# A change to a kernel

A Trainium2 kernel in Tile for eight cores. Each change is traced through the code before it is run; then its result is given, and at the end why.

## The inputs

From the reference program:

~~~python
kernel_name = 'mk_xattn_seq_d1_seqx_r2_9a43aa'
~~~

The reference program's inputs, by name, type and shape, before any split over the cores:

~~~text
x: bfloat16 [8, 512, 1024]
ctx_2048: bfloat16 [8, 512, 1024]
mask_Bx1xSxS2_ff0: bfloat16 [8, 1, 512, 512]
L0_xattn_Wq: bfloat16 [1024, 1024]
L0_xattn_bq: bfloat16 [1024]
L0_xattn_Wk: bfloat16 [1024, 256]
L0_xattn_bk: bfloat16 [256]
L0_xattn_Wv: bfloat16 [1024, 256]
L0_xattn_bv: bfloat16 [256]
L0_xattn_Wo: bfloat16 [1024, 1024]
L0_xattn_bo: bfloat16 [1024]
L0_xattn_gamma: bfloat16 [1024]
L0_xattn_beta: bfloat16 [1024]
~~~

## The kernel

This version passes the check below.

~~~python
import concourse.bass as bass
import concourse.tile as tile
from concourse import mybir
from concourse.libnrt import (
    PhysicalAddress,
    get_dma_mask_from_physical,
    logical_to_physical_core_id,
)
from concourse.masks import make_identity
from contextlib import ExitStack
F32 = mybir.dt.float32
I32 = mybir.dt.int32
BF16 = mybir.dt.bfloat16
ACT = mybir.ActivationFunctionType
ALU = mybir.AluOpType
AX = mybir.AxisListType
ENG = mybir.EngineType
CORES = ("core_a", "core_b", "hbm")
def input_shard_spec():
    return {
        "x": (CORES, None, None),
        "ctx_2048": (CORES, None, None),
        "mask_Bx1xSxS2_ff0": (CORES, None, None, None),
    }
def kernel(tc, ins, outs):
    nc = tc.nc
    out = outs[0]
    x = ins["x"]
    ctx = ins["ctx_2048"]
    mask = ins["mask_Bx1xSxS2_ff0"]
    Wq, bq = ins["L0_xattn_Wq"], ins["L0_xattn_bq"]
    Wk, bk = ins["L0_xattn_Wk"], ins["L0_xattn_bk"]
    Wv, bv = ins["L0_xattn_Wv"], ins["L0_xattn_bv"]
    Wo, bo = ins["L0_xattn_Wo"], ins["L0_xattn_bo"]
    gamma, beta = ins["L0_xattn_gamma"], ins["L0_xattn_beta"]
    SCALE = 1.0 / (32.0 ** 0.5)
    EPS = 1e-6
    outer, es = ExitStack(), ExitStack()
    P1 = outer.enter_context(tc.sbuf_pool(name="persist", bufs=1))
    with es:
        WK = es.enter_context(tc.sbuf_pool(name="work", bufs=2))
        PT = es.enter_context(tc.sbuf_pool(name="ptp", bufs=10))
        PS_S = es.enter_context(tc.psum_pool(name="ps_s", bufs=3))
        PS_M = es.enter_context(tc.psum_pool(name="ps_m", bufs=2))
        xT = P1.tile([128, 8, 512], BF16, name="xT")
        cT = P1.tile([128, 8, 512], BF16, name="cT")
        wq = P1.tile([128, 8, 1024], BF16, name="wq")
        wk = P1.tile([128, 8, 256], BF16, name="wk")
        wv = P1.tile([128, 8, 256], BF16, name="wv")
        wo = P1.tile([128, 8, 1024], BF16, name="wo")
        qT = P1.tile([128, 8, 512], BF16, name="qT")
        kT = P1.tile([128, 2, 512], BF16, name="kT")
        v1 = P1.tile([128, 4, 8, 33], BF16, name="v1")
        em = P1.tile([128, 4, 512], BF16, name="em")
        xr = P1.tile([128, 4, 1024], BF16, name="xr")
        brow = P1.tile([10, 128], BF16, name="brow")
        bqk = P1.tile([128, 10], F32, name="bqk")
        bqt, bkt = bqk[:, 0:8], bqk[:, 8:10]
        bvb = P1.tile([128, 256], BF16, name="bvb")
        bob = P1.tile([128, 1024], BF16, name="bob")
        gab = P1.tile([128, 1024], BF16, name="gab")
        beb = P1.tile([128, 1024], BF16, name="beb")
        ident = P1.tile([128, 128], BF16, name="ident")
        recip = P1.tile([128, 4, 32], F32, name="recip")
        nhalf = P1.tile([128, 1], F32, name="nhalf")
        arena = P1.tile([128, 28, 1024], BF16, name="arena")
        wqr = arena[:, 0:8, :]
        mk = arena[:, 8:10, :].rearrange("p a n -> p (a n)").rearrange("p (c l) -> p c l", c=4)
        cnt = P1.tile([128, 3], F32, name="cnt")
        csum = P1.tile([128, 1], F32, name="csum")
        good1 = P1.tile([128, 128], F32, name="good1")
        good = P1.tile([128, 129], BF16, name="good")
        mine = P1.tile([128, 1], F32, name="mine")
        every = P1.tile([16, 8, 1], F32, name="every")
        ones = P1.tile([128, 128], BF16, name="ones")
        bads = P1.tile([16, 1], F32, name="bads")
        badi = P1.tile([16, 1], I32, name="badi")
        zm = arena[:, 10:12, :].rearrange("p a n -> p (a n)").rearrange("p (c l) -> p c l", c=4)
        zero = P1.tile([128, 256], BF16, name="zero")
        nc.vector.memset(ones[:], 1.0)
        nc.vector.memset(zero[:], 0.0)
        nc.vector.memset(nhalf[:], -0.5)
        nc.vector.memset(v1[:, :, :, 32:33], 1.0)
        def wview(W, c0, c1, b0=0, b1=8):
            return W[b0 * 128:b1 * 128, c0:c1].rearrange("(b p) n -> p b n", p=128)
        nc.sync.dma_start_transpose(out=cT[:, :, 0:128], in_=ctx[0, 0:128])
        nc.scalar.dma_start(out=wk[:], in_=wview(Wk, 0, 256))
        nc.sync.dma_start_transpose(out=cT[:, :, 128:256], in_=ctx[0, 128:256])
        nc.gpsimd.dma_start(out=brow[8:10, :], in_=bk.rearrange("(a r) -> a r", a=2))
        for a in range(2):
            nc.gpsimd.dma_start(
                out=brow[a * 4:a * 4 + 4, :].rearrange("j (g d) -> j g d", g=4),
                in_=bq[a * 512:(a + 1) * 512].rearrange("(g j d) -> j g d", g=4, j=4))
        nc.sync.dma_start_transpose(out=cT[:, :, 256:512], in_=ctx[0, 256:512])
        nc.sync.dma_start(out=wv[:], in_=wview(Wv, 0, 256))
        nc.sync.dma_start(out=bvb[:], in_=bv[:].partition_broadcast(128))
        nc.sync.dma_start(out=wqr[:, 0:4, 0:512], in_=wview(Wq, 0, 512, 0, 4))
        nc.sync.dma_start(out=wqr[:, 4:8, 0:512], in_=wview(Wq, 0, 512, 4, 8))
        nc.sync.dma_start_transpose(out=xT[:, :, 0:128], in_=x[0, 0:128])
        nc.sync.dma_start_transpose(out=xT[:, :, 128:256], in_=x[0, 128:256])
        nc.sync.dma_start_transpose(out=mk, in_=mask[0, 0])
        nc.sync.dma_start(out=wqr[:, :, 512:1024], in_=wview(Wq, 512, 1024))
        nc.sync.dma_start_transpose(out=xT[:, :, 256:512], in_=x[0, 256:512])
        nc.sync.dma_start(out=xr[:], in_=x[0].rearrange("(c p) n -> p c n", p=128))
        nc.sync.dma_start(out=bob[:], in_=bo[:].partition_broadcast(128))
        nc.sync.dma_start(out=wo[:], in_=wview(Wo, 0, 1024))
        nc.sync.dma_start(out=gab[:], in_=gamma[:].partition_broadcast(128))
        nc.sync.dma_start(out=beb[:], in_=beta[:].partition_broadcast(128))
        make_identity(nc, ident[:])
        bank = ["m"]
        def misc(dt=F32, n=512):
            if bank[0] == "s":
                return PS_S.tile([128, 2 * n], dt, name="spt", tag="sp")[:, 0:n]
            return PS_M.tile([128, n], dt, name="misc", tag="misc")
        bps = []
        def bias_t():
            bps.append(misc(BF16, 1024))
            nc.tensor.transpose(bps[0][:, 0:10], brow[:], ident[0:10, 0:10])
        def bias_c():
            nc.vector.tensor_copy(out=bqk[:], in_=bps[0][:, 0:10])
        def mask_exp():
            nc.scalar.activation(em[:].rearrange("p c l -> p (c l)"), mk.rearrange("p c l -> p (c l)"), ACT.Exp)
        def perm_q(a, b2, engs):
            B = slice(b2 * 4, b2 * 4 + 4)
            src = wqr[:, B, a * 512:(a + 1) * 512].rearrange("p b (g j d) -> p b g j d", g=4, j=4)
            dst = wq[:, B, a * 512:(a + 1) * 512].rearrange("p b (j g d) -> p b g j d", g=4, j=4)
            for j in range(4):
                if engs[j] == "act":
                    nc.scalar.copy(dst[:, :, :, j, :], src[:, :, :, j, :])
                else:
                    eng = nc.vector if engs[j] == "dve" else nc.gpsimd
                    eng.tensor_copy(out=dst[:, :, :, j, :], in_=src[:, :, :, j, :])
        def evict_bias(dst, src, b, eng):
            if eng == "act":
                nc.scalar.activation(dst, src, ACT.Identity, bias=b, scale=1.0)
            else:
                nc.vector.tensor_scalar(out=dst, in0=src, scalar1=b, scalar2=None, op0=ALU.add)
        kps = {}
        def proj_k(a, c0, c1):
            kps[a, c0] = ps = misc()
            for b in range(8):
                nc.tensor.matmul(ps[:, 0:c1 - c0], wk[:, b, a * 128:(a + 1) * 128], cT[:, b, c0:c1],
                                 start=b == 0, stop=b == 7)
        def evict_k(a, c0, c1):
            nc.vector.tensor_scalar(out=kT[:, a, c0:c1], in0=kps[a, c0][:, 0:c1 - c0],
                                    scalar1=bkt[:, a:a + 1], scalar2=None, op0=ALU.add)
        qps = {}
        def proj_q(lc, a, j):
            L = slice(lc * 128, (lc + 1) * 128)
            if j == 0:
                qps[lc, a] = misc()
            for b in range(8):
                nc.tensor.matmul(qps[lc, a][:, j * 128:(j + 1) * 128],
                                 wq[:, b, a * 512 + j * 128:a * 512 + (j + 1) * 128], xT[:, b, L],
                                 start=b == 0, stop=b == 7)
        def evict_q(lc, a):
            L = slice(lc * 128, (lc + 1) * 128)
            nc.vector.tensor_tensor(out=qT[:, a * 4:a * 4 + 4, L],
                                    in0=qps[lc, a][:].rearrange("p (j l) -> p j l", j=4),
                                    in1=bqt[:, a * 4:a * 4 + 4].unsqueeze(2).to_broadcast([128, 4, 128]),
                                    op=ALU.add)
        vps = {}
        def proj_v(c):
            vps[c] = ps = misc()
            for b in range(8):
                nc.tensor.matmul(ps[:, 0:256], cT[:, b, c * 128:(c + 1) * 128], wv[:, b, :], start=b == 0, stop=b == 7)
        def evict_v(c):
            nc.vector.tensor_tensor(out=v1[:, c, :, 0:32], in0=vps[c][:, 0:256].rearrange("p (g d) -> p g d", d=32),
                                    in1=bvb[:].rearrange("p (g d) -> p g d", d=32), op=ALU.add)
        pts = {}
        sps = {}
        def burst(k):
            lc, a, c = bursts[k]
            L = slice(lc * 128, (lc + 1) * 128)
            pts[lc, a, c] = PT.tile([128, 4, 512], BF16, name="pt", tag="pt")
            for g in range(4):
                if g % 2 == 0:
                    sps[k, g // 2] = sp = PS_S.tile([128, 1024], F32, name="sp", tag="sp")
                r = slice(32 * g, 32 * g + 32)
                nc.tensor.matmul(sp[:, g % 2 * 512:g % 2 * 512 + 512], kT[r, a, c * 128:(c + 1) * 128],
                                 qT[r, a * 4:a * 4 + 4, L], start=True, stop=True)
        def expo(k, g):
            nc.scalar.activation(pts[bursts[k]][:, 2 * g:2 * g + 2, :].rearrange("p g n -> p (g n)"), sps[k, g][:],
                                 ACT.Exp, scale=SCALE)
        def mult(k, eng, g0=0, g1=4):
            lc, a, c = bursts[k]
            L = slice(lc * 128, (lc + 1) * 128)
            v = pts[lc, a, c][:, g0:g1, :].rearrange("p g (j l) -> p (g j) l", j=4)
            e = em[:, c, L].unsqueeze(1).to_broadcast([128, 4 * (g1 - g0), 128])
            eng.tensor_tensor(out=v, in0=v, in1=e, op=ALU.mult)
        os_, pvs = {}, {}
        def pv(lc, a, gp, half):
            if half == 0:
                pvs[lc, a, gp] = misc()
            ps = pvs[lc, a, gp]
            g = gp * 2 + half
            for j in range(4):
                hh = half * 4 + j
                for c in range(4):
                    nc.tensor.matmul(ps[:, hh * 33:hh * 33 + 33],
                                     pts[lc, a, c][:, g, j * 128:(j + 1) * 128], v1[:, c, a * 4 + g, :],
                                     start=c == 0, stop=c == 3)
        def pv_last(gp, c0, c1):
            if c0 == 0:
                pvs[3, 1, gp] = misc()
            for hh in range(8):
                g, j = gp * 2 + hh // 4, hh % 4
                for c in range(c0, c1):
                    nc.tensor.matmul(pvs[3, 1, gp][:, hh * 33:hh * 33 + 33],
                                     pts[3, 1, c][:, g, j * 128:(j + 1) * 128], v1[:, c, 4 + g, :],
                                     start=c == 0 and hh == 0, stop=c == 3 and hh == 7)
        def otr_last(gp):
            tps[3, 1, gp] = tp = misc(BF16, 1024)
            for b in range(2):
                nc.tensor.transpose(tp[:, b * 128:(b + 1) * 128],
                                    os_[3][:, 512 + (gp * 2 + b) * 128:512 + (gp * 2 + b + 1) * 128], ident[:])
        def evict_t_last(gp):
            if 3 not in oTs:
                oTs[3] = WK.tile([128, 8, 128], BF16, name="oT", tag="oT")
            nc.vector.tensor_copy(out=oTs[3][:, 4 + gp * 2:6 + gp * 2, :].rearrange("p b l -> p (b l)"),
                                  in_=tps[3, 1, gp][:, 0:256])
        def resid_last(n):
            ops[3, n] = misc()
            nc.tensor.matmul(ops[3, n][:], ident[:], xr[:, 3, n * 512:(n + 1) * 512], start=True, stop=False)
        def stat_last(n):
            if 3 not in sts:
                sts[3] = WK.tile([128, 2, 6], F32, name="st", tag="st")
            nc.vector.bn_stats(out=sts[3][:, n, :], in_=ops[3, n][:])
        def center_last(n):
            N = slice(n * 512, (n + 1) * 512)
            if n == 0:
                yos[3] = WK.tile([128, 1024], BF16, name="yo", tag="yo")
                ys[3] = WK.tile([128, 1024], BF16, name="y", tag="y")
            nc.vector.scalar_tensor_tensor(out=ys[3][:, N], in0=ops[3, n][:], scalar=mvs[3][:, 0:1], in1=gab[:, N],
                                           op0=ALU.subtract, op1=ALU.mult)
        def affine_last(n):
            N = slice(n * 512, (n + 1) * 512)
            nc.vector.scalar_tensor_tensor(out=yos[3][:, N], in0=ys[3][:, N], scalar=rss[3][:], in1=beb[:, N],
                                           op0=ALU.mult, op1=ALU.add)
        def filler():
            nc.tensor.matmul(misc()[:, 0:256], zero[:, 0:128], zero[:], start=True, stop=True)
        def evict_o(lc, a, gp):
            if lc not in os_:
                os_[lc] = WK.tile([128, 1024], BF16, name="o", tag="o")
            h0 = a * 16 + gp * 8
            pvv = pvs[lc, a, gp][:, 0:264].rearrange("p (h e) -> p h e", e=33)
            nc.vector.reciprocal(recip[:, lc, h0:h0 + 8], pvv[:, :, 32])
            nc.vector.tensor_tensor(out=os_[lc][:, h0 * 32:(h0 + 8) * 32].rearrange("p (h d) -> p h d", d=32),
                                    in0=pvv[:, :, 0:32],
                                    in1=recip[:, lc, h0:h0 + 8].unsqueeze(2).to_broadcast([128, 8, 32]),
                                    op=ALU.mult)
        oTs, ys, sts, tps = {}, {}, {}, {}
        def otr(lc, a):
            tps[lc, a] = tp = misc(BF16, 1024)
            for b in range(4):
                nc.tensor.transpose(tp[:, b * 128:(b + 1) * 128],
                                    os_[lc][:, a * 512 + b * 128:a * 512 + (b + 1) * 128], ident[:])
        def evict_t(lc, a):
            if lc not in oTs:
                oTs[lc] = WK.tile([128, 8, 128], BF16, name="oT", tag="oT")
            nc.vector.tensor_copy(out=oTs[lc][:, a * 4:a * 4 + 4, :].rearrange("p b l -> p (b l)"),
                                  in_=tps[lc, a][:, 0:512])
        ops = {}
        def oproj(lc, n, b0):
            N = slice(n * 512, (n + 1) * 512)
            if b0 == 0 and lc < 3:
                ops[lc, n] = misc()
            for b in range(b0, b0 + 2):
                nc.tensor.matmul(ops[lc, n][:], oTs[lc][:, b, :], wo[:, b, N], start=b == 0 and lc < 3, stop=b == 7)
        def resid(lc, n):
            N = slice(n * 512, (n + 1) * 512)
            if lc not in ys:
                ys[lc] = WK.tile([128, 1024], BF16, name="y", tag="y")
                sts[lc] = WK.tile([128, 2, 6], F32, name="st", tag="st")
            nc.vector.tensor_tensor(out=ys[lc][:, N], in0=ops[lc, n][:], in1=xr[:, lc, N], op=ALU.add)
        def stat(lc, n):
            nc.vector.bn_stats(out=sts[lc][:, n, :], in_=ys[lc][:, n * 512:(n + 1) * 512])
        mvs, ves, rss, yos = {}, {}, {}, {}
        def aggr(lc):
            mvs[lc] = WK.tile([128, 2], F32, name="mv", tag="mv")
            ves[lc] = WK.tile([128, 1], F32, name="ve", tag="ve")
            nc.vector.bn_aggr(out=mvs[lc][:], in_=sts[lc][:].rearrange("p a b -> p (a b)"))
            nc.vector.tensor_scalar(out=ves[lc][:], in0=mvs[lc][:, 1:2], scalar1=EPS, scalar2=None, op0=ALU.add)
        def rstd(lc):
            rss[lc] = WK.tile([128, 1], F32, name="rs", tag="rs")
            nc.gpsimd.tensor_tensor(out=rss[lc][:], in0=ves[lc][:], in1=nhalf[:], op=ALU.pow)
        def norm(lc):
            yos[lc] = WK.tile([128, 1024], BF16, name="yo", tag="yo")
            nc.vector.tensor_scalar(out=yos[lc][:], in0=ys[lc][:], scalar1=mvs[lc][:, 0:1], scalar2=rss[lc][:],
                                    op0=ALU.subtract, op1=ALU.mult)
        def scale_g(lc, eng):
            eng.tensor_tensor(out=yos[lc][:], in0=yos[lc][:], in1=gab[:], op=ALU.mult)
        def shift_b(lc, eng):
            eng.tensor_tensor(out=yos[lc][:], in0=yos[lc][:], in1=beb[:], op=ALU.add)
        def guard_m(i):
            op0, lim = [(ALU.is_gt, -200.0), (ALU.is_lt, -80.0), (ALU.is_gt, 16.0)][i]
            nc.vector.tensor_scalar(out=zm, in0=mk, scalar1=lim, scalar2=0.0, op0=op0, op1=ALU.add,
                                    accum_out=cnt[:, i:i + 1])
        def guard_mc():
            nc.vector.tensor_reduce(out=csum[:], in_=cnt[:], op=ALU.add, axis=AX.X)
            nc.vector.tensor_scalar(out=good[:, 128:129], in0=csum[:], scalar1=2048.0, scalar2=None, op0=ALU.is_equal)
        def guard_r(h0, h1):
            r = recip[:].rearrange("p c h -> p (c h)")[:, h0:h1]
            nc.vector.tensor_scalar(out=good1[:, h0:h1], in0=r, scalar1=2.0 ** -60, scalar2=None, op0=ALU.is_ge)
            nc.vector.scalar_tensor_tensor(out=good[:, h0:h1], in0=r, scalar=2.0 ** 60, in1=good1[:, h0:h1],
                                           op0=ALU.is_le, op1=ALU.mult)
        gps = []
        def guard_mm():
            gps.append(misc())
            nc.tensor.matmul(gps[0][:, 0:129], ones[:], good[:], start=True, stop=True)
        def guard_sum():
            nc.vector.tensor_reduce(out=mine[:], in_=gps[0][:, 0:129], op=ALU.add, axis=AX.X)
        def guard_send():
            cc = coll["cc"]
            cc.remote_dma_broadcast_einops(every[:], mine[0:16, :], remote_sem=cc.sems[5], repeat="R p f -> S p R f")
        def guard_all():
            coll["cc"].wait_inc(coll["cc"].sems[5], 16, acquire=[every[:]])
            nc.gpsimd.tensor_tensor(out=bads[:], in0=every[:, 0, :], in1=every[:, 1, :], op=ALU.add)
            for r in range(2, 8):
                nc.gpsimd.tensor_tensor(out=bads[:], in0=bads[:], in1=every[:, r, :], op=ALU.add)
            nc.gpsimd.tensor_scalar(out=badi[:], in0=bads[:], scalar1=-1.0, scalar2=8.0 * 128 * 129, op0=ALU.mult,
                                    op1=ALU.add)
        coll = {}
        def send(lc):
            yo = yos[lc]
            cc = coll["cc"]
            R = slice(lc * 128, (lc + 1) * 128)
            parts = [(lc, 0, 1024)] if lc < 3 else [(3, 0, 512), (4, 512, 1024)]
            for arm in tc.SwitchCoreId([ENG.Pool, ENG.SP], n=256):
                rank = arm.logical % 8
                root = logical_to_physical_core_id(arm.logical - rank, arm.node_id_4, trn_type="TRN2")
                if rank != 0:
                    pa = PhysicalAddress.from_phys(root, node_id=arm.node_id_4)
                    slot = (rank - 1) * 4 + lc
                    for s, c0, c1 in parts:
                        cc.remote_dma(
                            arena[:, slot, c0:c1], yo[:, c0:c1], remote_sem=cc.sems[s], pid=pa.pnc,
                            routing_id=pa.rid, dma_engine_mask=get_dma_mask_from_physical(arm.pa.phys, root))
                else:
                    inc = 0
                    for r in range(1, 8):
                        src = logical_to_physical_core_id(arm.logical + r, arm.node_id_4, trn_type="TRN2")
                        inc += bin(get_dma_mask_from_physical(src, root)).count("1")
                    if lc == 0:
                        cc.wait_entry_barrier(synchronizes=[arena[:]])
                    for s, c0, c1 in parts:
                        nc.sync.dma_start(out=out[0, R, c0:c1], in_=yo[:, c0:c1])
                    for s, c0, c1 in parts:
                        av = arena[:].rearrange("p (r c) n -> p r c n", c=4)[:, :, lc, c0:c1]
                        cc.wait_inc(cc.sems[s], inc, acquire=[av])
                        nc.sync.dma_start(out=out[1:8, R, c0:c1].rearrange("r p f -> p r f"), in_=av)
        units = [(0, 0), (1, 0), (0, 1), (1, 1), (2, 0), (2, 1), (3, 0), (3, 1)]
        bursts = [(lc, a, c) for lc, a in units for c in range(4)]
        pos = {u: i for i, u in enumerate(units)}
        LAST = 31
        todo = {}
        def op(key, eng, dur, deps, prio, f, *args, take=None, give=None):
            todo[key] = dict(key=key, eng=eng, dur=dur, deps=deps, prio=prio, f=f, args=args, take=take, give=give)
        arrive = {"cT0": 3.5, "wk": 5.0, "cT1": 5.9, "br": 5.9, "cT2": 7.7, "wv": 9.3, "bvb": 9.5, "wq0": 11.1,
                  "wq1": 12.7, "x0": 13.6, "x1": 14.5, "mk": 16.4, "wqB": 19.6, "x2": 21.4, "xr": 24.6, "bo": 25.4,
                  "wo": 31.8, "gam": 32.6, "be": 33.4}
        for a in range(2):
            for p, (c0, c1) in enumerate([(0, 128), (128, 256), (256, 512)]):
                dep = ["bt"] if p or a else []
                op(("k", a, p), "pe", 0.53 if p < 2 else 1.05, ["cT%d" % p, "wk"] + dep, -30 + p, proj_k, a, c0, c1,
                   take="m")
                op(("ke", a, p), "dve", 0.3 if p < 2 else 0.45, [("k", a, p), "bc"], 0, evict_k, a, c0, c1, give=1)
        op("bt", "pe", 0.1, ["br"], -31, bias_t, take="m")
        op("bc", "dve", 0.1, ["bt"], -1, bias_c, give=1)
        for c in range(4):
            op(("v", c), "pe", 1.05, ["wv", "cT%d" % min(c, 2)], -20, proj_v, c, take="m")
            op(("ve", c), "dve", 0.4, [("v", c), "bvb"], 0.5, evict_v, c, give=1)
        op(("p", 0, 0), "dve", 0.85, ["wq0"], 0.2, perm_q, 0, 0, ["dve"] * 4)
        op(("p", 0, 1), "dve", 0.85, ["wq1"], 0.2, perm_q, 0, 1, ["dve"] * 4)
        op(("p", 1, 0), "dve", 0.85, ["wqB"], 0.6, perm_q, 1, 0, ["dve"] * 4)
        op(("p", 1, 1), "dve", 0.85, ["wqB"], 0.6, perm_q, 1, 1, ["dve"] * 4)
        op("mc", "act", 1.8, ["mk"], 0.5, mask_exp)
        for u, (lc, a) in enumerate(units):
            for j in range(4):
                op(("q", lc, a, j), "pe", 0.53,
                   ["x%d" % min(lc, 2), ("p", a, 0), ("p", a, 1)] + ([("q", lc, a, j - 1)] if j else []),
                   4 * u - 2 if u else -25, proj_q, lc, a, j, take=None if j else "m")
            op(("qe", lc, a), "dve", 0.65, [("q", lc, a, 3), "bc"], 0, evict_q, lc, a, give=1)
            last = u == 7
            for c in range(4):
                k = 4 * u + c
                op(("s", k), "pe", 0.42, [("qe", lc, a), ("ke", a, min(c, 2))] + ([("s", k - 1)] if k else []),
                   0, burst, k, take="s")
                for g in range(2):
                    op(("e", k, g), "act", 0.84,
                       [("s", k)] + ([("e", k, g - 1)] if g else []) +
                       ([("w", k - 10)] if k >= 10 and g == 0 else []), k, expo, k, g, give="s")
                if k == 31:
                    for gp in range(2):
                        op(("x", k, gp), "dve", 0.62, [("e", k, gp), "mc"], -0.4, mult, k, nc.vector,
                           2 * gp, 2 * gp + 2)
                        op(("pv", lc, a, gp, 0), "pe", 0.66, [("x", 28 + cc) for cc in range(3)], 31 + gp / 2.0,
                           pv_last, gp, 0, 3, take="m")
                        op(("pv", lc, a, gp, 1), "pe", 0.24, [("x", k, gp), ("pv", lc, a, gp, 0)], -3,
                           pv_last, gp, 3, 4)
                        op(("oe", lc, a, gp), "dve", 0.6, [("pv", lc, a, gp, 1)], -2, evict_o, lc, a, gp, give=1)
                        op(("t", lc, a, gp), "pe", 0.2, [("oe", lc, a, gp)], -3, otr_last, gp, take="m")
                        op(("te", lc, a, gp), "dve", 0.27, [("t", lc, a, gp)], -3, evict_t_last, gp, give=1)
                    continue
                op(("x", k), "dve", 1.18, [("e", k, 1), "mc"], 1 + k / 1000.0, mult, k, nc.vector)
            for gp in range(0 if last else 2):
                for h in range(2):
                    op(("pv", lc, a, gp, h), "pe", 0.44,
                       [("x", 4 * u + c) for c in range(4)] + [("ve", c) for c in range(4)] +
                       ([("pv", lc, a, gp, 0)] if h else []), 4 * u + 5 + gp / 2.0,
                       pv, lc, a, gp, h, take=None if h else "m")
                op(("oe", lc, a, gp), "dve", 0.6, [("pv", lc, a, gp, 1)], 0, evict_o, lc, a, gp, give=1)
            if last:
                continue
            op(("t", lc, a), "pe", 0.32, [("oe", lc, a, 0), ("oe", lc, a, 1)], 4 * u + 6, otr, lc, a, take="m")
            op(("te", lc, a), "dve", 0.38, [("t", lc, a)], -0.5, evict_t, lc, a, give=1)
        for lc in range(4):
            ub = pos[lc, 1]
            op(("xa", lc), "pool", 2.1, ["xr", "bo"], 3 + lc, lambda lc: nc.gpsimd.tensor_tensor(
                out=xr[:, lc, :], in0=xr[:, lc, :], in1=bob[:], op=ALU.add), lc)
        for lc in range(3):
            ub = pos[lc, 1]
            for n in range(2):
                for b in range(0, 8, 2):
                    op(("o", lc, n, b), "pe", 0.53,
                       [("te", lc, 0), ("te", lc, 1)] +
                       ([("o", lc, n, b - 2)] if b else [("o", lc, 0, 6)] if n else []),
                       (4 * ub + 8 if lc < 2 else 30.6) + n / 10.0, oproj, lc, n, b, take=None if b else "m")
                op(("y", lc, n), "dve", 0.65, [("o", lc, n, 6), ("xa", lc)], -0.2, resid, lc, n, give=1)
                op(("st", lc, n), "dve", 0.7, [("y", lc, n)], 0.9 if lc < 2 else 1.0285, stat, lc, n)
            ln = 0.9 if lc < 2 else 1.0285
            op(("ag", lc), "dve", 0.3, [("st", lc, 0), ("st", lc, 1)], ln, aggr, lc)
            op(("rs", lc), "pool", 0.5, [("ag", lc)], 0, rstd, lc)
            op(("nm", lc), "dve", 0.45, [("rs", lc)], ln, norm, lc)
            e, ev, ed = ("pool", nc.gpsimd, 2.1) if lc < 1 else ("dve", nc.vector, 0.65)
            op(("ga", lc), e, ed, [("nm", lc), "gam"], ln, scale_g, lc, ev)
            op(("be", lc), e, ed, [("ga", lc), "be"], ln, shift_b, lc, ev)
            op(("sd", lc), "pool", 0.3, [("be", lc)], 0, send, lc)
        for n in range(2):
            op(("r", 3, n), "pe", 0.27, [("xa", 3), ("te", 3, 0)], 32, resid_last, n, take="m")
            for b in range(0, 8, 2):
                dep = [("o", 3, n, b - 2)] if b else [("r", 3, n)]
                op(("o", 3, n, b), "pe", 0.53, dep + [("te", 3, 0) if b < 4 else ("te", 3, 1, b // 2 - 2)],
                   32 if b < 4 else -2, oproj, 3, n, b)
            op(("st", 3, n), "dve", 0.72, [("o", 3, n, 6)], -1, stat_last, n)
        op(("ag", 3), "dve", 0.3, [("st", 3, 0), ("st", 3, 1)], 0, aggr, 3)
        op(("rs", 3), "pool", 0.5, [("ag", 3)], 0, rstd, 3)
        for n in range(2):
            op(("nm", 3, n), "dve", 0.65, [("ag", 3), "gam"], 0.5 + n, center_last, n)
            op(("af", 3, n), "dve", 0.65, [("nm", 3, n), ("rs", 3), "be"], n, affine_last, n)
        op(("sd", 3), "pool", 0.3, [("af", 3, 0), ("af", 3, 1)], 0, send, 3)
        for i in range(3):
            op(("g", i), "dve", 2.2, ["mk"], 1.3, guard_m, i)
        op("g4", "dve", 0.2, [("g", i) for i in range(3)], 1.3, guard_mc)
        op("gr", "dve", 0.35, [("oe", lc, a, gp) for lc in range(3) for a in range(2) for gp in range(2)], 1.03,
           guard_r, 0, 96)
        op("gl", "dve", 0.25, [("oe", 3, a, gp) for a in range(2) for gp in range(2)], -0.5, guard_r, 96, 128)
        op("gm", "pe", 0.15, ["gl", "gr", "g4"], -3, guard_mm, take="m")
        op("gs", "dve", 0.25, ["gm"], -0.5, guard_sum, give=1)
        op("gb", "pool", 0.3, [("sd", 3), "gs"], 0, guard_send)
        op("ga", "pool", 0.3, ["gb"], 0, guard_all)
        end = dict(arrive)
        LAT = 0.18
        free = {"s": 3, "m": 2}
        gives = []
        busy = {e: 0.0 for e in ("pe", "act", "dve", "pool")}
        order = []
        unit_of = {}
        t = 0.0
        def wdone(k):
            lc, a, c = bursts[k]
            return max((end.get(("pv", lc, a, gp, 1), 1e9) for gp in range(2)))
        def ready(o):
            for d in o["deps"]:
                if d[0] == "w":
                    if type(d) is tuple and wdone(d[1]) > t:
                        return False
                    if type(d) is tuple:
                        continue
                src = todo_eng.get(d)
                if end.get(d, 1e9) + (LAT if src != o["eng"] else 0.0) > t:
                    return False
            return True
        todo_eng = {k: o["eng"] for k, o in todo.items()}
        while todo:
            for tt, what in [g for g in gives if g[0] <= t]:
                free[what] += 1
            gives = [g for g in gives if g[0] > t]
            for e in ("act", "pool", "dve", "pe"):
                if busy[e] > t:
                    continue
                cand = [o for o in todo.values() if o["eng"] == e and ready(o)]
                if e == "dve":
                    cand = [o for o in cand if o["key"][0] != "x" or len(o["key"]) > 2 or not (
                        (o["key"][1] % 4 == 0 and busy["pool"] < t + 1.5) or
                        (o["key"][1] % 4 == 1 and o["key"][1] < 16 and busy["pool"] < t + 2.3))]
                if e == "pool" and not cand:
                    wait = [o for o in todo.values() if o["eng"] == "dve" and ready(o)]
                    cand = [o for o in wait if o["key"][0] == "x" and len(o["key"]) == 2
                            and (o["key"][1] % 4 == 0 or (o["key"][1] % 4 == 1 and o["key"][1] < 16))]
                    if cand:
                        o = min(cand, key=lambda o: o["prio"])
                        todo_eng[o["key"]] = "pool"
                        o.update(eng="pool", dur=4.05, args=(o["args"][0], nc.gpsimd))
                        cand = [o]
                if e == "pe":
                    tailed = ("s", LAST) not in todo
                    s = [o for o in cand if o["take"] == "s"]
                    if s:
                        soon = free["s"] + sum(1 for g in gives if g[1] == "s" and g[0] <= t + 0.2)
                        if soon >= 2:
                            cand = s
                        else:
                            cand = [o for o in cand if o["take"] != "s"]
                    nm = free["m"] + (free["s"] if tailed else 0)
                    held = sum(1 for kk in end if kk[0] == "o" and kk[3] == 0 and kk[1] < 3 and ("o", kk[1], kk[2], 6) not in end)
                    held += sum(1 for kk in end if kk[0] == "q" and kk[3] == 0 and ("q", kk[1], kk[2], 3) not in end)
                    cand = [o for o in cand if o["take"] != "m" or
                            (nm >= 1 and (tailed or held == 0 or o["key"][0] not in "qor"))]
                if not cand:
                    if e == "pe" and t > 0.8 and ("st", 3, 1) in todo and nm + tailed > 1:
                        order.append(dict(f=filler, args=(), key="f", pool="m" if free["m"] else "s"))
                        busy["pe"] = t + (0.13 if t > 5 else 0.21)
                    continue
                o = min(cand, key=lambda o: o["prio"])
                del todo[o["key"]]
                end[o["key"]] = busy[e] = t + o["dur"]
                order.append(o)
                if o["take"] == "s":
                    free["s"] -= 2
                elif o["take"] == "m":
                    if free["m"] > 0:
                        free["m"] -= 1
                        o["pool"] = "m"
                    else:
                        free["s"] -= 1
                        o["pool"] = "s"
                if o["give"]:
                    gives.append((end[o["key"]] + LAT, "s" if o["give"] == "s" else "m"))
            t += 0.04
            assert t < 400, len(todo)
        with tc.manual_schedule(engines={ENG.PE, ENG.DVE, ENG.Activation, ENG.Pool}):
            for o in order:
                if o["key"] == ("sd", 0):
                    coll["cc"] = es.enter_context(
                        tc.collective(replica_groups=[list(range(8))], shared_outs=[arena[:], every[:]], sems=6))
                bank[0] = o.get("pool", "m")
                o["f"](*o["args"])
    with outer:
        bad = nc.values_load(badi[0:1, 0:1], min_val=-8 * 128 * 129, max_val=8 * 128 * 129)
        with tc.If(bad != 0, preferred_fallthrough_block=False):
            inner = ExitStack()
            with inner:
                W = inner.enter_context(tc.sbuf_pool(name="slow", bufs=2))
                PA = inner.enter_context(tc.psum_pool(name="slow_a", bufs=2))
                PB = inner.enter_context(tc.psum_pool(name="slow_b", bufs=2))
                PC = inner.enter_context(tc.psum_pool(name="slow_c", bufs=2))
                full = [arena[:, 0:8, :], arena[:, 8:16, :], arena[:, 16:24, :], wq[:]]
                yo = xT[:].rearrange("p (c t) n -> p c (t n)", c=4)
                for lc in range(4):
                    L = slice(lc * 128, (lc + 1) * 128)
                    mrow = W.tile([128, 512], BF16, name="mrow", tag="mrow")
                    nc.sync.dma_start(out=mrow[:], in_=mask[0, 0, L, :])
                    ao = W.tile([128, 1024], BF16, name="ao", tag="ao")
                    for h in range(32):
                        a, g, j = h // 16, h // 4 % 4, h % 4
                        r = slice(32 * g, 32 * g + 32)
                        sp = PA.tile([128, 512], F32, name="ssp", tag="ssp")
                        nc.tensor.matmul(sp[:], qT[r, a * 4 + j, L], kT[r, a, :], start=True, stop=True)
                        t = W.tile([128, 512], F32, name="ts", tag="ts")
                        nc.vector.scalar_tensor_tensor(out=t[:], in0=sp[:], scalar=SCALE, in1=mrow[:], op0=ALU.mult,
                                                       op1=ALU.add)
                        mx = W.tile([128, 1], F32, name="mx", tag="mx")
                        nc.vector.tensor_reduce(out=mx[:], in_=t[:], op=ALU.max, axis=AX.X)
                        nc.vector.tensor_scalar(out=t[:], in0=t[:], scalar1=mx[:], scalar2=None, op0=ALU.subtract)
                        p = W.tile([128, 512], BF16, name="p", tag="p")
                        nc.scalar.activation(p[:], t[:], ACT.Exp)
                        tp = PB.tile([128, 512], BF16, name="stp", tag="stp")
                        for c in range(4):
                            nc.tensor.transpose(tp[:, c * 128:(c + 1) * 128], p[:, c * 128:(c + 1) * 128], ident[:])
                        pT = W.tile([128, 512], BF16, name="pT", tag="pT")
                        nc.vector.tensor_copy(out=pT[:], in_=tp[:])
                        pvp = PC.tile([128, 512], F32, name="spv", tag="spv")
                        for c in range(4):
                            nc.tensor.matmul(pvp[:, 0:33], pT[:, c * 128:(c + 1) * 128], v1[:, c, a * 4 + g, :],
                                             start=c == 0, stop=c == 3)
                        rc = W.tile([128, 1], F32, name="rc", tag="rc")
                        nc.vector.reciprocal(rc[:], pvp[:, 32:33])
                        nc.vector.tensor_scalar(out=ao[:, h * 32:(h + 1) * 32], in0=pvp[:, 0:32], scalar1=rc[:],
                                                scalar2=None, op0=ALU.mult)
                    aT = W.tile([128, 8, 128], BF16, name="aT", tag="aT")
                    for hf in range(2):
                        tp = PB.tile([128, 512], BF16, name="stp", tag="stp")
                        for b in range(4):
                            nc.tensor.transpose(tp[:, b * 128:(b + 1) * 128],
                                                ao[:, hf * 512 + b * 128:hf * 512 + (b + 1) * 128], ident[:])
                        nc.vector.tensor_copy(out=aT[:, hf * 4:hf * 4 + 4, :].rearrange("p b l -> p (b l)"), in_=tp[:])
                    y = W.tile([128, 1024], F32, name="sy", tag="sy")
                    st = W.tile([128, 2, 6], F32, name="sst", tag="sst")
                    for n in range(2):
                        N = slice(n * 512, (n + 1) * 512)
                        op_ = PA.tile([128, 512], F32, name="ssp", tag="ssp")
                        for b in range(8):
                            nc.tensor.matmul(op_[:], aT[:, b, :], wo[:, b, N], start=b == 0, stop=b == 7)
                        nc.vector.tensor_tensor(out=y[:, N], in0=op_[:], in1=xr[:, lc, N], op=ALU.add)
                        nc.vector.bn_stats(out=st[:, n, :], in_=y[:, N])
                    mv = W.tile([128, 2], F32, name="smv", tag="smv")
                    rs = W.tile([128, 1], F32, name="srs", tag="srs")
                    nc.vector.bn_aggr(out=mv[:], in_=st[:].rearrange("p a b -> p (a b)"))
                    nc.vector.tensor_scalar(out=rs[:], in0=mv[:, 1:2], scalar1=EPS, scalar2=None, op0=ALU.add)
                    nc.gpsimd.tensor_tensor(out=rs[:], in0=rs[:], in1=nhalf[:], op=ALU.pow)
                    nc.vector.tensor_scalar(out=y[:], in0=y[:], scalar1=mv[:, 0:1], scalar2=rs[:], op0=ALU.subtract,
                                            op1=ALU.mult)
                    nc.vector.tensor_tensor(out=y[:], in0=y[:], in1=gab[:], op=ALU.mult)
                    nc.vector.tensor_tensor(out=yo[:, lc, :], in0=y[:], in1=beb[:], op=ALU.add)
                with tc.collective(replica_groups=[list(range(8))], shared_outs=[arena[:], wq[:]], sems=4) as cc:
                    for lc in range(4):
                        cc.remote_dma_broadcast_einops(full[lc], yo[:, lc, :], remote_sem=cc.sems[lc],
                                                       repeat="R p f -> S p R f")
                    for lc in range(4):
                        cc.wait_inc(cc.sems[lc], 16, acquire=[full[lc]])
                for lc in range(4):
                    nc.sync.dma_start(out=out[:, lc * 128:(lc + 1) * 128, :].rearrange("r p f -> p r f"), in_=full[lc])
~~~

## The check

Each version is built for the chip and then run in the instruction-level simulator with its race detector on. The run must end, and the outputs must be finite and agree with the reference within bounds. A version can fail by a data race, a semaphore race, a deadlock, NaN or inf, wrong values, a read of memory that it has not written, or a refusal by the build. The simulator fills memory that was never written with NaN and refuses most reads of bytes that still belong to an earlier tile. Tile gives a tile its slot at its first write; tiles of one tag take their slots in the order in which the code first writes them, while other ready work may be reordered; a deadlock over slots is found when the kernel is built.

## Change 1, to the kernel above

~~~diff
--- before.py
+++ after.py
@@ -387,7 +387,7 @@
                 op(("s", k), "pe", 0.42, [("qe", lc, a), ("ke", a, min(c, 2))] + ([("s", k - 1)] if k else []),
                    0, burst, k, take="s")
                 for g in range(2):
-                    op(("e", k, g), "act", 0.84,
+                    op(("e", k, g), "act", 0.905,
                        [("s", k)] + ([("e", k, g - 1)] if g else []) +
                        ([("w", k - 10)] if k >= 10 and g == 0 else []), k, expo, k, g, give="s")
                 if k == 31:
@@ -467,6 +467,10 @@
         order = []
         unit_of = {}
         t = 0.0
+        held_in = {}
+        def bank_of(key):
+            n = {"q": 3, "pv": 4, "o": 3, "r": 3}.get(key[0]) if type(key) is tuple else None
+            return (("o",) if key[0] == "r" else (key[0],)) + tuple(key[1:n]) if n else key
         def wdone(k):
             lc, a, c = bursts[k]
             return max((end.get(("pv", lc, a, gp, 1), 1e9) for gp in range(2)))
@@ -507,7 +511,7 @@
                     tailed = ("s", LAST) not in todo
                     s = [o for o in cand if o["take"] == "s"]
                     if s:
-                        soon = free["s"] + sum(1 for g in gives if g[1] == "s" and g[0] <= t + 0.2)
+                        soon = free["s"] + sum(1 for g in gives if g[1] == "s" and g[0] <= t + 0.04)
                         if soon >= 2:
                             cand = s
                         else:
@@ -529,14 +533,13 @@
                 if o["take"] == "s":
                     free["s"] -= 2
                 elif o["take"] == "m":
-                    if free["m"] > 0:
-                        free["m"] -= 1
-                        o["pool"] = "m"
-                    else:
-                        free["s"] -= 1
-                        o["pool"] = "s"
+                    o["pool"] = held_in[bank_of(o["key"])] = "m" if free["m"] > 0 else "s"
+                    free[o["pool"]] -= 1
                 if o["give"]:
-                    gives.append((end[o["key"]] + LAT, "s" if o["give"] == "s" else "m"))
+                    what = "s" if o["give"] == "s" else [
+                        held_in[bank_of(d)] for d in o["deps"] if type(d) is not tuple and d in held_in or
+                        type(d) is tuple and bank_of(d) in held_in][0]
+                    gives.append((end[o["key"]] + LAT, what))
             t += 0.04
             assert t < 400, len(todo)
         with tc.manual_schedule(engines={ENG.PE, ENG.DVE, ENG.Activation, ENG.Pool}):
~~~

### Trace

1. The diff, hunk by hunk.
- `("e", k, g)`: modelled duration 0.84 becomes 0.905. It steers order only; the ACT instruction is unchanged.
- New dict `held_in` and helper `bank_of(key)`. These are host Python and touch no memory.
- The `soon` window for bursts shrinks from `t + 0.2` to `t + 0.04`. It affects when tag "sp" tiles are requested.
- A take of "m" records its pool in `held_in`, and a give returns to that pool. This affects which of `PS_M` (tag "misc") and `PS_S` (tag "sp") serves `misc()`, hence PSUM banks.
No semaphore, shape or index of a chip instruction changes. Only the sequence `order` and the choice `bank[0]` can differ.

2. Does the helper raise while the kernel is built? The return parses as `(prefix + tuple(key[1:n])) if n else key`. `"bt"` gives n = None and returns "bt". `("q",0,0,0)` gives `("q",0,0)`; `("pv",3,1,0,1)` gives `("pv",3,1,0)`; `("o",3,1,6)` and `("r",3,1)` both give `("o",3,1)`. `("rs",0)` is not in the dict and returns itself. No path indexes a string wrongly.

3. Does every op with `give=1` find a holder, or does `[...][0]` hit an empty list?
- "ke" depends on `("k",a,p)`, a taker; "bc" is not in `held_in`.
- "bc" depends on the string "bt", a taker.
- "ve" has `("v",c)`; "qe" has `("q",lc,a,3)`, mapped to the key recorded at j = 0.
- "oe" has `("pv",..,1)`, mapped to half 0's key, last unit included.
- "te" has `("t",lc,a)` or `("t",3,1,gp)`.
- "y" has `("o",lc,n,6)`, recorded at b = 0; `("xa",lc)` is absent.
- "gs" has "gm".
Expo gives "s" and skips the search. All eight kinds resolve to exactly one holder, so no exception arises.

4. Slot counts. `PS_S` has 3 tiles of [128,1024] F32, 4 KiB or two banks each, so six banks. `PS_M` has 2 tiles of 2 KiB, two banks. The sum is eight, unchanged. A `misc` from "s" is [128,1024] F32 or [128,2048] BF16, 4 KiB either way, the size of the tag.

5. Can the emitted order ask for a slot whose release is emitted later?
- First trips: burst 0 takes two of `free["s"]` = 3, leaving 1. Burst 1 needs `soon >= 2`, met only when an entry for `("e",0,0)` is in `gives`. That entry is appended together with the expo in `order`, so the expo precedes burst 1. `free["s"]` may dip to -1 briefly, repaired by the entry due within 0.04.
- Middle trip: burst 16 follows the same rule; the narrower window only delays it.
- Last: after burst 31, `tailed` is true and nm = m + s. With m = 0, nm >= 1 forces s >= 1; with s = -1, nm >= 1 forces m = 2. So the chosen pool has a counted free tile.

6. The tail before and after. Formerly a tile taken from "s" was returned to "m", so m could exceed the two real slots. Now the return goes to the real holder. The total m + s evolves by the same rule as before, so `nm >= 1` is not starved by the new accounting. The tail now asks for no slot before its release stands earlier in `order`. Since every release precedes the request that needs it, executing the list in sequence is a valid schedule, and in-order engine queues cannot form a slot cycle from it.

7. Fillers take an uncounted tile. Before the tail nm must exceed 1, so both m tiles are free. In the tail nm >= 1, and the pool is m if `free["m"]` else "s", both accurate now. A filler tile has no reader and is released after its matmul. `ops[3,n]` are never given back in the model; two of five tiles stay held, and the remaining three serve `pv_last`, `otr_last` and "gm".

8. Does the model loop finish before `t < 400`? A held "q" or "o" continues without a further take. Burst waits resolve as each expo's give falls due. At 0.905 the 64 expos add about 4 µs. The assert stays far away.

9. The untracked pools: `PT` has 10 slots. `("e",k,0)` for k >= 10 needs `wdone(k-10)`, so the PV matmuls reading that tile are earlier in `order`. For the `WK` tags with two slots, `os_[2]` is first written after pv(2,0) at priority 21, while t(0,1) has 14 and is ready many bursts earlier. `yos[3]` is written at `affine_last(0)`, after the final projection, long after send 1. Slower expos leave these gaps no smaller.

10. The arena: could a guard `("g",i)`, which reads `mk` in slots 8:10 and writes `zm` in 10:12, slide past `("sd",0)` where remote writes may land? Guards are ready from 16.4 with DVE priority 1.3. Send 0 waits for burst 11's unit, with eleven further expo pairs at 1.81 each after the first, then PV, projection, norm and two pool passes of 2.1, beyond 50. The DVE needs 6.6 µs of spare time in more than 30. A unit of four bursts lasts 7.2 µs against roughly 4 to 5 of DVE work, and longer expos add slack. This is an estimate, not an exact replay, yet the shift is toward earlier guards.

11. Do the results depend on pool choice? `evict_*`, `pv_last` and `stat_last` use the handle returned by `misc()`, columns 0:n. `pv_last` starts a bank once at hh = 0, c = 0, and its other columns overwrite where bits are clear, as the Trainium skill's PSUM page states for disjoint columns. A "s" tile's first 512 F32 columns are one whole bank, so no other group's start clears its bits.

12. Forecast. No fault is found. The riskiest new access is a tail `misc()` served by the other pool; `held_in[bank_of(...)]` with the matching give keeps its count exact. The remaining risk is an exact reordering not replayed by hand. A pass is expected.

Verdict before the run: it passes the check (chance of passing: 88 in 100).

### Result

The version passed the check.

## Why change 1 passed

A near version deadlocked:

~~~text
concourse.bass_interp.DeadlockException: Deadlock detected!
Tile misc_2282 (needed by I-2283, InstMatmult from kernel.py::209) is waiting for a slot of tag 'misc' (without tag= or offset=, a tile's tag is its name) of pool 'ps_m' (bufs=2); all of that tag's slots are held by misc_2269, misc_2280.
If the tiles on a line above must be live at the same time, raise bufs= for their tag or give some of them another tag.
Core 0, ins I-2284, InstMatmult from kernel.py::209 deadlocked waiting for instruction I-2283, InstMatmult from kernel.py::209 to start in instruction I-2284
[cut]
~~~

From that version to this one:

~~~diff
--- before.py
+++ after.py
@@ -468,4 +468,8 @@
         unit_of = {}
         t = 0.0
+        held_in = {}
+        def bank_of(key):
+            n = {"q": 3, "pv": 4, "o": 3, "r": 3}.get(key[0]) if type(key) is tuple else None
+            return (("o",) if key[0] == "r" else (key[0],)) + tuple(key[1:n]) if n else key
         def wdone(k):
             lc, a, c = bursts[k]
@@ -530,12 +534,11 @@
                     free["s"] -= 2
                 elif o["take"] == "m":
-                    if free["m"] > 0:
-                        free["m"] -= 1
-                        o["pool"] = "m"
-                    else:
-                        free["s"] -= 1
-                        o["pool"] = "s"
+                    o["pool"] = held_in[bank_of(o["key"])] = "m" if free["m"] > 0 else "s"
+                    free[o["pool"]] -= 1
                 if o["give"]:
-                    gives.append((end[o["key"]] + LAT, "s" if o["give"] == "s" else "m"))
+                    what = "s" if o["give"] == "s" else [
+                        held_in[bank_of(d)] for d in o["deps"] if type(d) is not tuple and d in held_in or
+                        type(d) is tuple and bank_of(d) in held_in][0]
+                    gives.append((end[o["key"]] + LAT, what))
             t += 0.04
             assert t < 400, len(todo)
~~~

The tail was the weak place. Once burst 31 is placed, `nm = free["m"] + (free["s"] if tailed else 0)` lets `misc()` draw on both `PS_M` (two slots) and `PS_S` (three). It is then enough that every request stands in `order` after the release it needs.

In the near version a tile taken from "s" was still credited to "m" by `"s" if o["give"] == "s" else "m"`. `free["m"]` could thus exceed the slots really free, and the next take, testing `free["m"] > 0`, named pool "m". Its message fits: `misc_2282` waits for tag 'misc' of `ps_m` while `misc_2269` and `misc_2280` hold both slots. The waiting matmul, `kernel.py::209`, is the one in `pv_last` (counting from the diff's line 387), so `misc_2282` is a `pvs[3, 1, gp]` bank. The message does not say which ops took the two holders. Likely one holder is an `ops[3, n]` bank or another late tile whose reader comes later in program order.

Here `held_in[bank_of(o["key"])]` records the pool at the take, and the give looks that record up, so each credit returns to its own pool. Before the tail only "m" is drawn, so the two accountings agree there. The deciding rule, that the wait for a slot must not precede its release where that release depends on the waiting instruction or on work queued behind it, rests on the code and the message.

The trace in hindsight. Step 1 is too narrow where it says that only `order` and `bank[0]` can differ: the modelled times also decide whether some `("x", k)` multiplies run on the DVE or on Pool (`o.update(eng="pool", ...)`), and how many fillers are emitted. Step 6 decided it: it saw that a tile taken from "s" was credited to "m", and that the total was unchanged while the split was wrong. Step 3's recount holds: eight kinds of give (ke, bc, ve, qe, oe, te, y, gs), each with one holder. Step 5's case of -1 holds too: `nm >= 1` then needs both "m" tiles. Step 8's 64 × 0.065 = 4.16 is right. Step 10 rests on an estimate, as it says, and step 9 on priorities rather than a replay; the pass settles for this order that the guards and the "work" tags raised no fault in the simulator. It does not replay them on a chip (not run).

To carry over. When a host-side model hands out tiles from two pools to fix an issue order, check that each release is credited to the pool its tile came from; a right total with a wrong split can still ask for a slot that is not free.
